# A change to a kernel

A Trainium2 kernel in raw Bass. Each change is traced through the code before it is run; then its result is given, and at the end why.

## The inputs

From the reference program:

~~~python
kernel_name = 'mk_seq_preln_d4_jaxref_r8_61da82'
~~~

The reference program's inputs, by name, type and shape:

~~~text
L0_attn_x: float32 [4, 512, 128]
L0_attn_Wq: float32 [128, 128]
L0_attn_Wk: float32 [128, 128]
L0_attn_Wv: float32 [256, 128]
L0_attn_Wg: float32 [256, 128]
L0_attn_Wgk1: float32 [32, 128]
L0_attn_Wgk2: float32 [128, 32]
L0_attn_bgk2: float32 [128]
L0_attn_Wout: float32 [128, 256]
L0_attn_rms_w: float32 [64]
L0_ffn_w_gate: float32 [16, 128]
L0_ffn_w1_e: float32 [16, 64, 128]
L0_ffn_w3_e: float32 [16, 64, 128]
L0_ffn_w2_e: float32 [16, 128, 64]
L0_ffn_w1_s: float32 [128, 128]
L0_ffn_w3_s: float32 [128, 128]
L0_ffn_w2_s: float32 [128, 128]
L1_attn_q_a: float32 [16, 128, 64]
L1_attn_q_b: float32 [16, 64, 8]
L1_attn_k_a: float32 [16, 128, 64]
L1_attn_k_b: float32 [16, 64, 8]
L1_attn_v_w: float32 [128, 128]
L1_attn_v_b: float32 [128]
L1_attn_o_w: float32 [128, 128]
L1_attn_o_b: float32 [128]
L1_ffn_up: float32 [8, 256, 128]
L1_ffn_gate: float32 [8, 256, 128]
L1_ffn_down: float32 [8, 128, 256]
L1_ffn_router: float32 [8, 128]
L1_ffn_w_up_s: float32 [256, 128]
L1_ffn_w_gate_s: float32 [256, 128]
L1_ffn_w_down_s: float32 [128, 256]
L2_attn_ln1_g: float32 [128]
L2_attn_ln1_b: float32 [128]
L2_attn_ln2_g: float32 [128]
L2_attn_ln2_b: float32 [128]
L2_attn_ca_sub_w: float32 [2, 384, 128]
L2_attn_ca_Wl_w: float32 [1, 2]
L2_attn_ca_W_w: float32 [384, 128]
L2_attn_ca_B_w: float32 [384, 128]
L2_attn_ca_sub_b: float32 [2, 384]
L2_attn_ca_Wl_b: float32 [1, 2]
L2_attn_ca_W_b: float32 [384]
L2_attn_ca_B_b: float32 [384]
L2_attn_cp_sub_w: float32 [2, 128, 128]
L2_attn_cp_Wl_w: float32 [1, 2]
L2_attn_cp_W_w: float32 [128, 128]
L2_attn_cp_B_w: float32 [128, 128]
L2_attn_cp_sub_b: float32 [2, 128]
L2_attn_cp_Wl_b: float32 [1, 2]
L2_attn_cp_W_b: float32 [128]
L2_attn_cp_B_b: float32 [128]
L2_attn_cf_sub_w: float32 [2, 512, 128]
L2_attn_cf_Wl_w: float32 [1, 2]
L2_attn_cf_W_w: float32 [512, 128]
L2_attn_cf_B_w: float32 [512, 128]
L2_attn_cf_sub_b: float32 [2, 512]
L2_attn_cf_Wl_b: float32 [1, 2]
L2_attn_cf_W_b: float32 [512]
L2_attn_cf_B_b: float32 [512]
L2_attn_cm_sub_w: float32 [2, 128, 512]
L2_attn_cm_Wl_w: float32 [1, 2]
L2_attn_cm_W_w: float32 [128, 512]
L2_attn_cm_B_w: float32 [128, 512]
L2_attn_cm_sub_b: float32 [2, 128]
L2_attn_cm_Wl_b: float32 [1, 2]
L2_attn_cm_W_b: float32 [128]
L2_attn_cm_B_b: float32 [128]
L2_ffn_w1_w: float32 [512, 128]
L2_ffn_w1_s: float32 [512]
L2_ffn_w2_w: float32 [512, 128]
L2_ffn_w2_s: float32 [512]
L2_ffn_h1_w: float32 [512, 512]
L2_ffn_h1_s: float32 [512]
L2_ffn_h2_w: float32 [512, 512]
L2_ffn_h2_s: float32 [512]
L2_ffn_w3_w: float32 [128, 512]
L2_ffn_w3_s: float32 [128]
L3_attn_Wq: float32 [1024, 128]
L3_attn_bq: float32 [1024]
L3_attn_Wk: float32 [1024, 128]
L3_attn_bk: float32 [1024]
L3_attn_Wv: float32 [1024, 128]
L3_attn_bv: float32 [1024]
L3_attn_Wo: float32 [128, 1024]
L3_attn_bo: float32 [128]
L3_ffn_wg: float32 [128, 8]
L3_ffn_w1: float32 [8, 128, 512]
L3_ffn_b1: float32 [8, 512]
L3_ffn_w2: float32 [8, 512, 128]
L3_ffn_b2: float32 [8, 128]
~~~

## The kernel

This version passes the check below. Parts that the changes do not touch are left out, as marked.

~~~python
from contextlib import ExitStack
import concourse.bass as bass
from concourse import mybir
import numpy as np
STAGES = (0, 1, 2, 3, 4, 5, 6, 7)
ALU = mybir.AluOpType
ACT = mybir.ActivationFunctionType
AX = mybir.AxisListType
F32 = mybir.dt.float32
F32R = mybir.dt.float32r
BF16 = mybir.dt.bfloat16
U32 = mybir.dt.uint32
P = 128
B, S, D = 4, 512, 128
TPC = S // P
NT = B * TPC
# ... lines 17 to 24 left out
class Steps:
    def __init__(self, eng, sem, base, total):
        self.eng, self.sem, self.base, self.total, self.n = eng, sem, base, total, 0
# ... lines 28 to 36 left out
    def end(self):
        assert self.n == self.total, (self.sem, self.n, self.total)
class Shared:
    def __init__(self, nc, ctx, weights, extra):
# ... lines 41 to 43 left out
        self.ident = ctx.enter_context(nc.sbuf_tensor("ident", [P, P], F32))
# ... lines 45 to 53 left out
    def sem(self, name):
        s = self.sems.enter_context(self.nc.semaphore(name))
        self.fresh.append(s)
        return s
# ... lines 58 to 63 left out
        out, at = {}, 0
# ... lines 65 to 68 left out
    def spare(self, ctx, name, stage, n):
        order = list(self.weights)
        at = order.index(stage) + 1
# ... lines 72 to 75 left out
        return ctx.enter_context(self.nc.sbuf_tensor(name, [P, n], F32))[:, :]
    def gen(self, w):
        out, at = {}, 0
# ... lines 79 to 90 left out
        at = order.index(stage) + 1
        if at < len(order):
            self.load_weights(eng, order[at])
class LayerNorm:
    def __init__(self, sh, ctx, tag, ps=None, src=None, keep=None, affine=None, split=False):
# ... lines 96 to 100 left out
        self.sh, self.ps, self.keep, self.affine = sh, ps, keep, affine
        self.src = sh.x if src is None else src
        sb = lambda n, shape: ctx.enter_context(nc.sbuf_tensor(f"{tag}_{n}", shape, F32))
        sem = lambda n: sh.sem(f"{tag}_{n}")
# ... lines 105 to 113 left out
    def vector(self, dve):
# ... lines 115 to 122 left out
        for t in range(NT):
# ... lines 124 to 128 left out
            nc.vector.tensor_scalar(self.xn_tile(c, i), self.src[:, t, :], self.mv[:, t, 0:1],
                                    self.rstd[:, t:t + 1], ALU.subtract, ALU.mult).then_inc(self.s_xn, 1)
# ... lines 131 to 137 left out
    def gpsimd(self, pool, between=None):
        nc = self.sh.nc
        for c in range(B):
# ... lines 141 to 144 left out
            nc.gpsimd.tensor_scalar(self.rstd[:, ts], self.mv[:, ts, 1], LN_EPS, 1.0,
                                    ALU.add, ALU.mult).then_inc(self.s_eps, 1)
# ... lines 147 to 159 left out
    def scalar(self, act):
        nc = self.sh.nc
        for c in range(B):
            act.wait_ge(self.s_T, c + 1)
            dst, ps = self.sh.xnT[:, c * S:(c + 1) * S], self.ps[c % 2][:, :]
            if self.split:
                nc.scalar.copy(self.hi[:, c * S:(c + 1) * S], ps).then_inc(self.s_hi, 1)
# ... lines 167 to 171 left out
class SplitWeights:
# ... lines 173 to 178 left out
    def scalar(self):
        for n, piece in enumerate(self.pieces):
            self.nc.scalar.copy(self.parts[n][0][:, :], piece).then_inc(self.s_hi, 1)
# ... lines 182 to 186 left out
def ranks(nc, st, rank, s, before, gt, eq, parts=(0, 1, 2)):
# ... lines 188 to 210 left out
def gated_linear_attention(sh, stage, heads=4, dk=32, dv=64, rank=32, gate_norm=32.0, rms_eps=1e-5):
# ... lines 212 to 217 left out
    with ExitStack() as ctx:
        sb = lambda m, shape, dt=F32: ctx.enter_context(nc.sbuf_tensor(f"{tag}_{m}", shape, dt))
        sem = lambda m: sh.sem(f"{tag}_{m}")
        bank = lambda m, n=1: ctx.enter_context(nc.psum_tensor(f"{tag}_{m}", [P, n, S], F32))
        odd = [bank(f"odd_jobs{i}")[:, 0, :] for i in range(2)]
# ... lines 223 to 263 left out
        last = halves[1] + ["y"]
# ... lines 265 to 292 left out
        def _(pool):
# ... lines 294 to 313 left out
            def weigh_gate(c, r, uses):
                pool.wait_ge(s_gates, (c + 1) * TPC)
                nc.gpsimd.tensor_tensor(gate[:, :, :].rearrange("p i (h e) -> p (i h) e", h=heads),
                                        gate[:, :, :].rearrange("p i (h e) -> p (i h) e", h=heads),
                                        w["rms_w"].unsqueeze(1).broadcast_to([P, TPC * heads, dv]), MUL).then_inc(s_gw, 1)
# ... lines 319 to 324 left out
        def _(pe):
# ... lines 326 to 329 left out
            def take(r, uses, job):
# ... lines 331 to 333 left out
                return odd[k % 2]
# ... lines 335 to 365 left out
            def pair_round(c, n):
                for m in rounds[n]:
                    level = GLA_LEVELS.index(m) if m else 0
                    keys, queries = (zkq[:, level, :],) * 2 if m else (kT, qT)
                    for i in range(TPC):
                        at = i * P
                        for h in range(heads):
                            rows = slice(h * dk, (h + 1) * dk)
# ... lines 374 to 377 left out
                            elif m == 32:
# ... lines 379 to 398 left out
            def rest(c, r, uses):
# ... lines 400 to 402 left out
                for n in (1, 2):
                    pe.wait_ge(s_zkq, c * (NL + 2) + GLA_LEVELS.index(rounds[n][-1]) + 1)
                    pe.wait_ge(s_taken, c * 3 + n)
                    if n == 2:
                        ps = take(r, uses, "kd")
                        pe.wait_ge(s_zkq, c * (NL + 2) + NL + 1)
                        for i in range(TPC):
                            last = nc.tensor.transpose(ps[:, i * P:(i + 1) * P], zkq[:, F_LAST, i * P:(i + 1) * P],
                                                       sh.ident[:, :])
                        last.then_inc(s_kdT, 1)
                    pair_round(c, n)
            def output(c, r, uses):
                pe.wait_ge(s_og, c + 1)
                for i in range(TPC):
                    for k in range(2):
                        last = nc.tensor.transpose(ps_o[:, k, i * P:(i + 1) * P], og[:, i, k * P:(k + 1) * P], sh.ident[:, :])
# ... lines 419 to 429 left out
        def _(act):
# ... lines 431 to 437 left out
            def project(c, r, uses):
                nc.scalar.copy(xc[:, :], sh.xnT[:, cols(c)]).then_inc(s_xc, 1)
                act.wait_ge(s_proj, c * 3 + 1)
                nc.scalar.copy(gk[:, :], odd[uses["gk"] % 2][0:rank, :]).then_inc(s_gk, 1)
                act.wait_ge(s_gk, c + 1)
                freed(act, uses["gk"])
                for n, (name, dst) in enumerate((("q", qT), ("k", kT))):
                    act.wait_ge(s_proj, c * 3 + n + 2)
                    nc.scalar.activation(dst[:, :], odd[uses[name] % 2], ACT.Copy,
# ... lines 447 to 458 left out
            def decay(c, r, uses):
                act.wait_ge(s_b, c + 1)
                nc.scalar.copy(b[:, :], odd[uses["b"] % 2]).then_inc(s_bs, 1)
# ... lines 462 to 465 left out
            def output(c, r, uses):
                act.wait_ge(s_ogT, c + 1)
                for k in range(2):
                    nc.scalar.copy(ogT[:, k, :], ps_o[:, k, :]).then_inc(s_ogTs, 1)
            def rest(c, r, uses):
                for i in range(TPC):
                    act.wait_ge(s_vg, c * TPC + i + 1)
                    nc.scalar.activation(gate[:, i, :], odd[uses["vg", i] % 2][:, E:2 * E], ACT.Silu).then_inc(s_gates, 1)
# ... lines 474 to 476 left out
                nc.scalar.copy(pairs[0:64, :, :, 64:P], cut(0, 64, place[64])).then_inc(s_rect, 1)
                for k in (0, 64):
                    nc.scalar.copy(pairs[k:k + 32, :, :, k + 32:k + 64], cut(k, 32, place[32])).then_inc(s_rect, 1)
                act.wait_ge(s_kdT, c + 1)
                nc.scalar.copy(kdec[:, :, :].rearrange("p i d -> p (i d)"), odd[uses["kd"] % 2]).then_inc(s_kd, 1)
# ... lines 482 to 484 left out
                for k in range(TPC):
                    rows = slice(k * W, (k + 1) * W)
                    nc.scalar.copy(pairs[rows, :, :, rows], near[rows, :, :, :]).then_inc(s_win, 1)
            run(act, {"project": project, "decay": decay, "rest": rest}, {"states": states, "output": output})
        @block.vector
        def _(dve):
# ... lines 491 to 508 left out
            wide = lambda n: masks[:, n, :].unsqueeze(1).unsqueeze(1).broadcast_to([P, heads, TPC, W])
            low_round = lambda m: ps_a[:, :, place[m]:place[m] + TPC * W].rearrange("p h (i t) -> p h i t", i=TPC)
            by_head = lambda a: a.rearrange("p i (h e) -> p (i h) e", h=heads)
            def steps(c, sem, total, at, end):
                st = Steps(dve, sem, c * total, end)
                st.n = at
                return st
            def project(c, r, uses):
                st = steps(c, s_in, IN_STEPS, 0, 3)
                dve.wait_ge(s_z, c + 1)
                st.then(nc.vector.tensor_tensor(by_chunk(z[:, :]), by_chunk(odd[uses["z"] % 2]),
                                                w["bgk2"].unsqueeze(1).broadcast_to([P, TPC, P]), ADD))
# ... lines 521 to 527 left out
            def states(c, r, uses):
                st = steps(c, s_out, OUT_STEPS, 0, 13)
                for i in range(TPC - 1):
# ... lines 531 to 533 left out
                    for h in range(heads):
                        rows, e = slice(h * dk, (h + 1) * dk), slice(h * dv, (h + 1) * dv)
                        ps = odd[uses["S", i] % 2]
# ... lines 537 to 556 left out
            def output(c, r, uses):
                st = steps(c, s_out, OUT_STEPS, 13, OUT_STEPS)
                dve.wait_ge(s_rms, c + 1)
                st.then(nc.vector.tensor_tensor(by_head(og[:, :, :]),
                                                ps_o[:, :, :].rearrange("p k (i h e) -> p (k i h) e", h=heads, e=dv),
                                                rrms[:, :].unsqueeze(2).broadcast_to([P, TPC * heads, dv]), MUL))
# ... lines 563 to 565 left out
                nc.vector.tensor_tensor(sh.x[:, tiles(c), :], sh.x[:, tiles(c), :],
                                        odd[uses["y"] % 2].rearrange("p (t d) -> p t d", t=TPC), ADD).then_inc(s_x, 1)
# ... lines 568 to 570 left out
            def rest(c, r, uses):
                st = steps(c, s_in, IN_STEPS, 4, IN_STEPS)
                for i in range(TPC):
                    dve.wait_ge(s_gates, c * TPC + i + 1)
                    nc.vector.tensor_copy(v[:, i, :], odd[uses["vg", i] % 2][:, 0:E]).then_inc(s_vgs, 1)
                    dve.wait_ge(s_vgs, c * TPC + i + 1)
                    freed(dve, uses["vg", i])
                for n, m in enumerate(GLA_LEVELS):
# ... lines 579 to 581 left out
                    for src, half in ((kT, slice(0, m)), (qT, slice(m, 2 * m))):
# ... lines 583 to 606 left out
def route_groups(nc, st, part, s, comb, before, gt, eq, small, groups=4, top_groups=2, top=4):
# ... lines 608 to 616 left out
    masked, rank, total = region(0, e), region(1, e), region(2, 1)
# ... lines 618 to 628 left out
    if part == 2:
        wide = allowed.unsqueeze(2).broadcast_to([P, n, g])
        st.then(nc.vector.tensor_tensor(by_group(masked), by_group(s), wide, ALU.mult))
# ... lines 632 to 635 left out
    if part == 5:
        st.then(nc.vector.scalar_tensor_tensor(out=masked, in0=rank, scalar=top - 0.5, in1=s,
                                               op0=ALU.is_lt, op1=ALU.mult))
        st.then(nc.vector.tensor_reduce(total, masked, AX.X, ALU.add))
        st.then(nc.vector.tensor_scalar(total, total, 1e-6, None, ALU.add))
        st.then(nc.vector.reciprocal(total, total))
        st.then(nc.vector.tensor_tensor(comb, masked, total.broadcast_to([P, TPC, e]), ALU.mult))
ROUTE_TOP1_STEPS = (1, 2, 2, 1, 5)
ROUTE_GROUPS_STEPS = (5, 6, 3, 2, 2, 5, 5)
def routed_ffn(sh, stage, n_exp, f_exp, f_shared, score_func, route, part_steps):
    nc, w, tag = sh.nc, sh.w(stage), f"s{stage}"
    n_shared = f_shared // P
    route_steps = sum(part_steps)
    units = n_exp * f_exp // P + n_shared
    K = 3 * n_exp
    with ExitStack() as ctx:
        sb = lambda n, shape, dt=F32: ctx.enter_context(nc.sbuf_tensor(f"{tag}_{n}", shape, dt))
        sem = lambda n: sh.sem(f"{tag}_{n}")
        bank = lambda n, shape=(P, S), dt=F32: ctx.enter_context(nc.psum_tensor(f"{tag}_{n}", list(shape), dt))
# ... lines 655 to 678 left out
        before = sb("before", [P, n_exp, n_exp], BF16)
# ... lines 680 to 717 left out
        def _(pe):
# ... lines 719 to 727 left out
            with pe.Fori(0, B) as c:
                def gate_up(u):
# ... lines 730 to 732 left out
                    us = slice(u % UPP * P, (u % UPP + 1) * P)
# ... lines 734 to 781 left out
        def _(dve):
# ... lines 783 to 792 left out
            def route_part(c, part):
                st = Steps(dve, s_route, c * route_steps + sum(part_steps[:part]), part_steps[part])
# ... lines 795 to 802 left out
            with dve.Fori(0, B) as c:
                for u in range(units):
# ... lines 805 to 809 left out
                    if u < n_shared:
                        nc.vector.tensor_tensor(hidden[:, u % 2, :], silu[:, u % 2, :], ps_up[u % 2][:, :],
                                                ALU.mult).then_inc(s_hidden, 1)
                    else:
                        nc.vector.tensor_tensor(gated[:, u % 2, :], silu[:, u % 2, :], ps_up[u % 2][:, :],
                                                ALU.mult).then_inc(s_gated, 1)
                        dve.wait_ge(s_gated, c * (units - n_shared) + u - n_shared + 1)
                        nc.vector.tensor_tensor(hidden[:, u % 2, :], gated[:, u % 2, :], ps_comb[u % 2][:, :],
                                                ALU.mult).then_inc(s_hidden, 1)
                    if 1 <= u <= n_parts:
                        dve.wait_ge(s_route, c * route_steps + route_steps + sum(part_steps[:u - 1]))
# ... lines 821 to 824 left out
def ternary_ffn(sh, stage, hid=512):
    nc, w, tag = sh.nc, sh.w(stage), f"s{stage}"
    n = hid // P
    with ExitStack() as ctx:
        sb = lambda m, shape, dt=F32: ctx.enter_context(nc.sbuf_tensor(f"{tag}_{m}", shape, dt))
        sem = lambda m: sh.sem(f"{tag}_{m}")
        bank = lambda m, shape=(P, S): ctx.enter_context(nc.psum_tensor(f"{tag}_{m}", list(shape), F32))
# ... lines 832 to 866 left out
        def _(pe):
# ... lines 868 to 872 left out
            with pe.Fori(0, B) as c:
                pe.wait_ge(ln.s_hi, c + 1)
                for f in range(n):
# ... lines 876 to 878 left out
                    fs = slice(f * P, (f + 1) * P)
# ... lines 880 to 884 left out
                for i, ps, s_free, s_done in ((0, ps_a, s_h1, s_p1), (1, ps_b, s_h2, s_p2)):
                    layer = split.parts[2 + i * n:2 + (i + 1) * n]
                    for f in range(n):
                        fs = slice(f * P, (f + 1) * P)
# ... lines 889 to 934 left out
        def _(dve):
# ... lines 936 to 939 left out
            for k in range(n):
                nc.vector.tensor_tensor(w3s[:, k, :], w["w3"][:, k * D:(k + 1) * D], w["w3_s"],
                                        ALU.mult).then_inc(s_w3, 1)
# ... lines 943 to 945 left out
            with dve.Fori(0, B) as c:
                for f in range(n):
# ... lines 948 to 950 left out
                    nc.vector.scalar_tensor_tensor(out=h0[:, f, :], in0=ps_b[f % 2][:, :],
                                                   scalar=w["w2_s"][:, f:f + 1], in1=silu[:, f % 2, :],
                                                   op0=ALU.mult, op1=ALU.mult).then_inc(s_h0, 1)
# ... lines 954 to 961 left out
QUADS = H8 // 4
def causal_plan(q):
# ... lines 964 to 969 left out
    if q == -1:
        return fetch(1) + first(1) + [("maxsplit", 0), ("maxT", 0)]
    c, g = divmod(q, QUADS)
    units = first(q + 2) if q + 2 < B * QUADS else []
    plan = []
    for r in range(5):
        plan += units[2 * r:2 * r + 1]
        if c < B:
            plan.append(("exp", q, r))
        plan += units[2 * r + 1:2 * r + 2] + units[10:] * (r == 4)
        if r in (0, 1) and q + 1 < B * QUADS:
            plan.append(("maxT" if r else "maxsplit", q + 1))
        if r == 1 and q:
            plan.append(("pv", q - 1))
        if r == 2 and g == 0 and c < B:
            plan.append(("v", c))
        if r == 3 and q:
            plan.append(("turn", q - 1))
        if r == 4 and g == 0 and q:
            plan.append(("oT", c - 1))
            if c == B:
                plan.append(("y", c - 1))
        if r == 0 and g == 1 and c:
            plan.append(("y", c - 1))
        if g == 2 and r >= 2 and c + 2 < B:
            plan.append(fetch(c + 2)[r - 2])
    return plan
def causal_attention(sh, stage, ctx, ln, pa, p1, p2, po, pm, wq, wk, wv, wo, qk_bias, v_bias, o_bias, scale,
# ... lines 998 to 1001 left out
    sb = lambda m, shape, dt=F32: ctx.enter_context(nc.sbuf_tensor(f"{tag}_{m}", shape, dt))
    sem = lambda m: sh.sem(f"{tag}_{m}")
# ... lines 1004 to 1014 left out
    mT = sb("maxT", [3 * 4, S], BF16)
    pb = sb("probs_b", [P, 2, 4, 256])
    oq = sb("o_quad", [P, S])
    recip = sb("recip", [P, TPC, 4])
    o = sb("o", [P, TPC, D])
    oT = ln.xn[:, 0, :, :].rearrange("p i d -> p (i d)")
# ... lines 1021 to 1027 left out
    s_mrow = [sem(f"max_rows_loaded{i}") for i in range(2)]
# ... lines 1029 to 1031 left out
    s_rec, s_norm = sem("recip_done"), sem("o_normalised")
# ... lines 1033 to 1037 left out
    plan = [item for q in range(-2, B * QUADS + 1) for item in causal_plan(q)]
    fills = {}
    for item in plan:
        if item[0] in ("q", "k", "maxT", "v", "turn", "oT", "y"):
            fills[item] = len(fills)
    block = ctx.enter_context(nc.Block())
    @block.sync
    def _(sp):
# ... lines 1046 to 1068 left out
        def max_rows(q):
# ... lines 1070 to 1073 left out
            sp.dma_start(qs[R:R + 3, c % 2, 4 * g:4 * g + 4, :],
                         sh.scratch_max[c, 12 * g:12 * g + 12].rearrange("(k h) n -> k h n", k=3)).then_inc(s_mrow[q % 2], 16)
# ... lines 1076 to 1085 left out
    def _(pool):
# ... lines 1087 to 1105 left out
        for c in range(B):
            ts = slice(c * TPC, (c + 1) * TPC)
            nc.gpsimd.tensor_tensor(resid[:, ts, :], resid[:, ts, :],
                                    o_bias.unsqueeze(1).broadcast_to([P, TPC, D]), ALU.add).then_inc(s_bias, 1)
# ... lines 1110 to 1119 left out
        if hs is not None:
            for c in range(B):
                ts = slice(c * TPC, (c + 1) * TPC)
# ... lines 1123 to 1125 left out
    def _(pe):
# ... lines 1127 to 1131 left out
        def project(c, name):
            pe.wait_ge(s_used, fills[name, c]) if fills[name, c] else None
# ... lines 1134 to 1167 left out
        def values(q):
# ... lines 1169 to 1174 left out
            for j in range(TPC):
                at, n = {0: 0, 1: 512, 3: 896}.get(j), S - j * P
                for x in range(4):
                    prob = pb[:, q % 2, x, :] if j == 2 else pa[:, q % 2, x, at:at + n]
                    last = nc.tensor.matmul(po[32 * x:32 * x + 32, j * P:S], v32[:, j, 4 * g + x, :], prob,
                                            start=(j == 0), stop=(j == TPC - 1), skip_group_check=True)
            last.then_inc(s_pv, 1)
        def turn(q):
            pe.wait_ge(s_oq, q + 1)
            pe.wait_ge(s_used, fills["turn", q])
            for i in range(TPC):
                last = nc.tensor.transpose(pm[:, i * P:(i + 1) * P], oq[:, i * P:(i + 1) * P], sh.ident[:, :])
            last.then_inc(s_turn, 1)
        def max_transposes(q):
            pe.wait_ge(s_msplit, 5 * (q + 1))
            pe.wait_ge(s_used, fills["maxT", q])
# ... lines 1191 to 1195 left out
        def turn_out(c):
            pe.wait_ge(s_norm, 4 * (c + 1))
            pe.wait_ge(s_used, fills["oT", c])
            for i in range(TPC):
                last = nc.tensor.transpose(pm[:, i * P:(i + 1) * P], o[:, i, :], sh.ident[:, :])
            last.then_inc(s_oT, 1)
        def project_out(c):
            pe.wait_ge(s_used, fills["y", c])
            for i in range(TPC):
                last = nc.tensor.matmul(pm[:, i * P:(i + 1) * P], oT[:, i * P:(i + 1) * P], wo, start=True, stop=True)
            last.then_inc(s_y, 1)
        for item in plan:
            if item[0] in ("q", "k", "v"):
                project(item[1], item[0])
            elif item[0] == "max":
# ... lines 1211 to 1214 left out
            elif item[0] == "maxT":
                max_transposes(item[1])
            elif item[0] == "exp":
                if item[2] == 0:
                    pe.wait_ge(s_mrow[item[1] % 2], 16 * (item[1] // 2 + 1))
                scores_less_max(*item[1:])
            elif item[0] == "pv":
                values(item[1])
            elif item[0] == "turn":
                turn(item[1])
            elif item[0] == "oT":
                turn_out(item[1])
            elif item[0] == "y":
                project_out(item[1])
    @block.scalar
    def _(act):
        before_scalar(act)
        for item in plan:
            if item[0] in ("q", "k"):
# ... lines 1234 to 1236 left out
                elif d:
# ... lines 1238 to 1243 left out
            elif item[0] == "maxT":
# ... lines 1245 to 1248 left out
                nc.scalar.copy(mT[:, :], pm[0:12, 0:S // 2].bitcast(BF16)).then_inc(s_mT, 1)
                act.wait_ge(s_mT, q + 1)
                act.sem_inc(s_used, 1)
            elif item[0] == "exp":
# ... lines 1253 to 1259 left out
            elif item[0] == "pv":
# ... lines 1261 to 1264 left out
                nc.scalar.copy(oq[:, :], po[:, :]).then_inc(s_oq, 1)
            elif item[0] == "oT":
                act.wait_ge(s_oT, item[1] + 1)
                nc.scalar.copy(oT, pm[:, :]).then_inc(s_oTs, 1)
# ... lines 1269 to 1271 left out
    def _(dve):
        before_vector(dve)
        resid = sh.x if hs is None else hs
        for item in plan:
# ... lines 1276 to 1289 left out
            elif item == ("split", 0):
# ... lines 1291 to 1295 left out
            elif item[0] == "max":
# ... lines 1297 to 1303 left out
            elif item[0] == "maxsplit":
# ... lines 1305 to 1313 left out
            elif item[0] == "turn":
# ... lines 1315 to 1318 left out
                nc.vector.reciprocal(recip[:, :, :], quad[:, :, :, HD8]).then_inc(s_rec, 1)
                dve.wait_ge(s_rec, q + 1)
                if g == 0 and c >= 1:
                    dve.wait_ge(s_oT, c)
                nc.vector.tensor_tensor(
                    o[:, :, 32 * g:32 * g + 32].rearrange("p t (x d) -> p t x d", x=4), quad[:, :, :, 0:HD8],
                    recip[:, :, :].unsqueeze(3).broadcast_to([P, TPC, 4, HD8]), ALU.mult).then_inc(s_norm, 1)
                dve.wait_ge(s_norm, q + 1)
                dve.sem_inc(s_used, 1)
            elif item[0] == "y":
# ... lines 1329 to 1331 left out
                ts = slice(d * TPC, (d + 1) * TPC)
# ... lines 1333 to 1336 left out
def low_rank_attention(sh, stage):
    nc, w, tag = sh.nc, sh.w(stage), f"s{stage}"
    R = 64
    with ExitStack() as ctx:
        bank = lambda m, shape=(P, S): ctx.enter_context(nc.psum_tensor(f"{tag}_{m}", list(shape), F32))
        p1 = [bank(f"for_max{i}") for i in range(2)]
        p2 = [bank(f"scores{i}", (P, 1024)) for i in range(2)]
        po, pm = bank("pv"), bank("odd_jobs")
# ... lines 1345 to 1348 left out
        def factors_tensor(pe):
            for k in range(2):
                rows = slice(k * R, (k + 1) * R)
# ... lines 1352 to 1358 left out
        def factors_scalar(act):
            for k in range(2):
                act.wait_ge(s_prod, k + 1)
                nc.scalar.copy(weff[:, k, :], p2[k][:, 0:D]).then_inc(s_weff, 1)
# ... lines 1363 to 1368 left out
        causal_attention(sh, stage, ctx, ln, pa, p1, p2, po, pm, weff[:, 0, :], weff[:, 1, :], w["v"], w["o"], None,
# ... lines 1370 to 1373 left out
def generated_attention(sh, stage):
    nc, w, tag = sh.nc, sh.w(stage), f"s{stage}"
    width = sum(n for _, n in L2_SEGMENTS)
    with ExitStack() as ctx:
        bank = lambda m, shape=(P, S): ctx.enter_context(nc.psum_tensor(f"{tag}_{m}", list(shape), F32))
        sem = lambda m: sh.sem(f"{tag}_{m}")
        p1 = [bank(f"for_max{i}") for i in range(2)]
        p2 = [bank(f"scores{i}", (P, 1024)) for i in range(2)]
        po, pm = bank("pv"), bank("odd_jobs")
# ... lines 1383 to 1392 left out
        def params_vector(dve):
# ... lines 1394 to 1397 left out
            nc.vector.tensor_tensor(w["sub0"], w["sub0"], W, ALU.mult).then_inc(s_gen, 1)
# ... lines 1399 to 1424 left out
        causal_attention(sh, stage, ctx, ln, pa, p1, p2, po, pm, ca[:, 0:D], ca[:, D:2 * D], ca[:, 2 * D:3 * D],
# ... lines 1426 to 1428 left out
def generated_mlp(sh, stage, hid=512):
# ... lines 1430 to 1432 left out
    with ExitStack() as ctx:
        sb = lambda m, shape, dt=F32: ctx.enter_context(nc.sbuf_tensor(f"{tag}_{m}", shape, dt))
        sem = lambda m: sh.sem(f"{tag}_{m}")
        bank = lambda m, shape=(P, S): ctx.enter_context(nc.psum_tensor(f"{tag}_{m}", list(shape), F32))
# ... lines 1437 to 1445 left out
        def _(pool):
            ln.gpsimd(pool)
            for c in range(B):
                ts = slice(c * TPC, (c + 1) * TPC)
                nc.gpsimd.tensor_tensor(sh.x[:, ts, :], sh.x[:, ts, :],
                                        gen["cm_b"].unsqueeze(1).broadcast_to([P, TPC, D]), ALU.add).then_inc(s_bias, 1)
# ... lines 1452 to 1489 left out
def generated_block(sh, stage):
    nc = sh.nc
    with ExitStack() as ctx:
        sh.hs = ctx.enter_context(nc.sbuf_tensor("hs", [P, NT, D], F32))
        generated_attention(sh, stage)
        generated_mlp(sh, stage)
def full_plan(pairs):
    plan = [("proj", g, k) for g in range(2) for k in range(2)]
    plan += [("max", 0, j) for j in range(TPC)] + [("maxT", 0)] + [("v", 0, u) for u in range(2 * TPC)]
    total = B * pairs
    for g in range(total + 1):
# ... lines 1501 to 1515 stand in the diff
    SLOTS = 3
    with ExitStack() as ctx:
        sb = lambda m, shape, dt=F32: ctx.enter_context(nc.sbuf_tensor(f"{tag}_{m}", shape, dt))
        sem = lambda m: sh.sem(f"{tag}_{m}")
        bank = lambda m, n=1: ctx.enter_context(nc.psum_tensor(f"{tag}_{m}", [P, n, S], F32))
        pj = [bank(f"odd_jobs{i}")[:, 0, :] for i in range(2)]
        p1, p2 = bank("for_max", 2), bank("scores", 2)
        po = [bank(f"pv{i}")[:, 0, :] for i in range(2)]
        ln = LayerNorm(sh, ctx, tag, [p2[:, i, :] for i in range(2)])
        hi = [sb(f"{m}_hi", [P, SLOTS, S], F32R) for m in "qk"]
        lo = [sb(f"{m}_lo", [P, SLOTS, S], F32R) for m in "qk"]
# ... lines 1527 to 1552 stand in the diff
            what = item[0]
            if what == "proj":
                return s_lo, 2 * item[1] + item[2] + 1
# ... lines 1556 to 1564 stand in the diff
        @block.sync
        def _(sp):
            sh.load_next(sp, stage)
        @block.gpsimd
        def _(pool):
            nc.gpsimd.memset(ones[:, :], 1.0).then_inc(s_const, 1)
            nc.gpsimd.memset(pick[:, :].bitcast(F32), 0.0).then_inc(s_const, 1)
            nc.gpsimd.memset(negmax[:, :, :, :], 0.0).then_inc(s_const, 1)
            pool.wait_ge(s_const, 3)
            for x in range(2):
                nc.gpsimd.memset(pick[x * dh:x * dh + 1, :].bitcast(F32), 1.0).then_inc(s_const, 1)
                pool.wait_ge(s_const, 4 + x)
# ... lines 1577 to 1580 left out
            for c in range(B):
                ts = slice(c * TPC, (c + 1) * TPC)
                nc.gpsimd.tensor_tensor(sh.x[:, ts, :], sh.x[:, ts, :],
                                        bo[:, :].unsqueeze(1).broadcast_to([P, TPC, D]), ALU.add).then_inc(s_bias, 1)
            for g in range(B * PAIRS):
# ... lines 1586 to 1594 left out
                nc.gpsimd.tensor_tensor(acc[:, g % 2, :, :], added[:, 0, :, :], added[:, 1, :, :],
                                        ALU.add).then_inc(s_acc, 1)
        @block.tensor
        def _(pe):
            pe.wait_ge(sh.wsem[stage], 16)
            ln.tensor(pe)
            for k in range(PAIRS):
                last = nc.tensor.matmul(po[0][:, 0:D], w["bv"][:, k:k + 1].broadcast_to([P, P]),
# ... lines 1603 to 1607 left out
            def odd_bank(item):
                k = fills[item]
                if k >= 2:
                    pe.wait_ge(*emptied(odd[k - 2]))
                return pj[k % 2]
            for item in plan:
                what = item[0]
                if what == "proj":
                    _, g, k = item
                    c, n = divmod(g, PAIRS)
                    ps = odd_bank(item)
                    nc.tensor.matmul(ps, w["w" + "qk"[k]][:, n * P:(n + 1) * P], sh.xnT[:, c * S:(c + 1) * S],
                                     start=True, stop=True).then_inc(s_proj, 1)
                elif what == "v":
                    _, c, u = item
                    i, half = divmod(u, 2)
                    ps = odd_bank(item)
                    nc.tensor.matmul(ps, sh.xnT[:, c * S + i * P:c * S + (i + 1) * P], w["wv"][:, half * S:(half + 1) * S],
                                     start=True, stop=True).then_inc(s_v, 1)
                elif what == "max":
# ... lines 1628 to 1632 left out
                    for x in range(2):
                        rows = slice(x * dh, (x + 1) * dh)
# ... lines 1635 to 1637 left out
                elif what == "maxT":
                    g = item[1]
                    ps = odd_bank(item)
                    pe.wait_ge(s_neg, TPC * (g + 1))
                    for j in range(TPC):
                        last = nc.tensor.transpose(ps[:, j * P:(j + 1) * P],
                                                   negmax[:, j, :, :].rearrange("p x r -> p (x r)"), sh.ident[:, :])
                    last.then_inc(s_maxT, 1)
                elif what == "sc":
                    _, g, j = item
                    at, slot = slice(j * P, (j + 1) * P), g % SLOTS
                    if j == 0:
                        pe.wait_ge(s_lo, 2 * g + 2)
                        pe.wait_ge(s_mrow, g + 1)
                    if g or j:
                        pe.wait_ge(s_exp, TPC * g + j)
                    for part in range(4):
                        for x in range(2):
                            rows = slice(x * dh, (x + 1) * dh)
# ... lines 1657 to 1662 left out
                elif what == "pv":
                    _, g, j = item
                    c, n = divmod(g, PAIRS)
                    pe.wait_ge(s_exp, TPC * g + j + 1)
                    if j == 0 and n == 0:
                        pe.wait_ge(s_vs, NV * (c + 1))
                    if j == 0 and g >= 2:
                        pe.wait_ge(s_norm, g - 1)
                    for x in range(2):
                        last = nc.tensor.matmul(po[g % 2][x * dh:(x + 1) * dh, :],
                                                v[:, c % 2, j, (2 * n + x) * dh:(2 * n + x + 1) * dh],
                                                probs[:, g % 2, j, x, :], start=(j == 0), stop=(j == TPC - 1))
                    if j == TPC - 1:
                        last.then_inc(s_pv, 1)
                elif what == "sum":
# ... lines 1678 to 1696 stand in the diff
                    pe.wait_ge(s_norm, PAIRS * (c + 1))
                    for n in range(PAIRS):
                        last = nc.tensor.matmul(ps[:, 0:D], oT[:, n, i * P:(i + 1) * P], w["wo"][:, n * D:(n + 1) * D],
                                                start=(n == 0), stop=(n == PAIRS - 1))
                    last.then_inc(s_y, 1)
        @block.scalar
        def _(act):
            act.wait_ge(sh.wsem[stage], 16)
            ln.scalar(act)
            for item in plan:
                what = item[0]
                if what == "proj":
                    _, g, k = item
                    n = g % PAIRS
                    act.wait_ge(s_proj, 2 * g + k + 1)
                    nc.scalar.activation(hi[k][:, g % SLOTS, :], pj[fills[item] % 2], ACT.Identity,
                                         bias=w["b" + "qk"[k]][:, n:n + 1]).then_inc(s_hi, 1)
                elif what == "maxT":
# ... lines 1715 to 1732 stand in the diff
                    act.wait_ge(s_v, NV * c + u + 1)
                    if c >= 2 and u == 0:
                        act.wait_ge(s_pv, PAIRS * (c - 1))
                    nc.scalar.copy(v[:, c % 2, i, half * S:(half + 1) * S], pj[fills[item] % 2]).then_inc(s_vs, 1)
                elif what == "sc":
                    _, g, j = item
                    act.wait_ge(s_sc, TPC * g + j + 1)
                    if j == 0 and g >= 2:
                        act.wait_ge(s_pv, g - 1)
                        act.wait_ge(s_acc, g - 1)
                    nc.scalar.activation(probs[:, g % 2, j, :, :], p2[:, :, :], ACT.Exp, scale=dh ** -0.5).then_inc(s_exp, 1)
        @block.vector
        def _(dve):
# ... lines 1746 to 1748 left out
            nc.vector.tensor_tensor(bo[:, :], po[0][:, 0:D], w["bo"], ALU.add).then_inc(s_bo, 1)
            dve.wait_ge(s_const, 5)
            for item in plan:
                what = item[0]
                if what == "proj":
                    _, g, k = item
                    n = g % PAIRS
                    dve.wait_ge(s_hi, 2 * g + k + 1)
                    nc.vector.scalar_tensor_tensor(out=lo[k][:, g % SLOTS, :], in0=pj[fills[item] % 2],
                                                   scalar=w["b" + "qk"[k]][:, n:n + 1],
                                                   in1=hi[k][:, g % SLOTS, :].bitcast(F32),
                                                   op0=ALU.add, op1=ALU.subtract).then_inc(s_lo, 1)
                elif what == "max":
                    _, g, j = item
                    dve.wait_ge(s_max, TPC * g + j + 1)
# ... lines 1764 to 1784 stand in the diff
                    dve.wait_ge(s_y, t + 1)
                    dve.wait_ge(s_bias, c + 1)
                    nc.vector.tensor_tensor(sh.x[:, t, :], sh.x[:, t, :], pj[fills[item] % 2][:, 0:D],
                                            ALU.add).then_inc(s_x, 1)
def dispatched_ffn(sh, stage, n_exp=8, hid=512, top=2):
    nc, w, tag = sh.nc, sh.w(stage), f"s{stage}"
    cap = top * (-(-T // n_exp))
    slots = n_exp * cap
    U = top * NT
    n_up, n_slot = hid // P, cap // P
    assert cap == S
    GROUP = 4
    with ExitStack() as ctx:
        sb = lambda m, shape, dt=F32: ctx.enter_context(nc.sbuf_tensor(f"{tag}_{m}", shape, dt))
        sem = lambda m: sh.sem(f"{tag}_{m}")
        bank = lambda m: ctx.enter_context(nc.psum_tensor(f"{tag}_{m}", [P, S], F32))
# ... lines 1801 to 1818 left out
        ones = sb("ones", [P, P], BF16)
        before = sb("before", [P, n_exp, n_exp])
# ... lines 1821 to 1831 left out
        total = sb("gate_sum", [P, NT])
# ... lines 1833 to 1883 left out
        def _(pool):
            nc.gpsimd.memset(ones[:, :], 1.0).then_inc(s_const, 1)
# ... lines 1886 to 1912 left out
        def _(pe):
# ... lines 1914 to 1925 left out
            nc.tensor.matmul(ps_count[:, U * n_exp:], ones[:, :], flat, start=True, stop=True).then_inc(s_count, 1)
            def turn(e):
# ... lines 1928 to 1930 left out
                for i in range(n_slot):
                    last = nc.tensor.transpose(ps_t[e % 2][:, i * P:(i + 1) * P], rows[:, e % 3, i, 0:D], sh.ident[:, :])
# ... lines 1933 to 1963 left out
        def _(act):
# ... lines 1965 to 1968 left out
            for e in range(n_exp):
# ... lines 1970 to 1972 left out
                nc.scalar.copy(rowsT[:, e % 2, :], ps_t[e % 2][:, :]).then_inc(s_rowsT, 1)
# ... lines 1974 to 1981 left out
        def _(dve):
# ... lines 1983 to 1991 left out
            wide = lambda a: a.unsqueeze(2).broadcast_to([P, a.shape[1], n_exp])
            per_e = lambda a: a.unsqueeze(1).broadcast_to([P, U, n_exp])
            twice = lambda a: a.unsqueeze(1).broadcast_to([P, top] + a.shape[1:])
# ... lines 1995 to 2000 left out
            st.then(nc.vector.reciprocal(stat[:, :], stat[:, :]))
            st.then(nc.vector.tensor_tensor(probs[:, :, :], probs[:, :, :], wide(stat[:, :]), ALU.mult))
# ... lines 2003 to 2011 left out
            for k in range(top):
                st.did(nc.vector.tensor_tensor(picked[:, k * NT:(k + 1) * NT, :], chosen[:, k * NT:(k + 1) * NT, :],
                                               probs[:, :, :], ALU.mult))
            st.wait()
            st.then(nc.vector.tensor_reduce(gate[:, :], picked[:, :, :], AX.X, ALU.add))
            st.then(nc.vector.tensor_tensor(total[:, :], gate[:, 0:NT], gate[:, NT:], ALU.add))
            st.then(nc.vector.reciprocal(total[:, :], total[:, :]))
            for k in range(top):
                st.did(nc.vector.tensor_tensor(gate[:, k * NT:(k + 1) * NT], gate[:, k * NT:(k + 1) * NT], total[:, :],
                                               ALU.mult))
# ... lines 2022 to 2032 left out
            st.then(nc.vector.tensor_tensor(picked[:, :, :], picked[:, :, :], chosen[:, :, :], ALU.mult))
            st.then(nc.vector.tensor_reduce(loc[:, :], picked[:, :, :], AX.X, ALU.add))
            st.then(nc.vector.tensor_tensor(picked[:, :, :], chosen[:, :, :], per_e(base[:, :]), ALU.mult))
# ... lines 2036 to 2040 left out
            st.did(nc.vector.tensor_tensor(gate[:, :], gate[:, :], valid[:, :], ALU.mult))
            st.then(nc.vector.tensor_tensor(where[:, :], where[:, :], spare[:, :], ALU.subtract))
            st.then(nc.vector.tensor_tensor(where[:, :], where[:, :], valid[:, :], ALU.mult))
# ... lines 2044 to 2048 left out
            n_first = upto[:, k, NT + NT - 1, :].unsqueeze(2).broadcast_to([P, n_exp, n_slot])
            at.then(nc.vector.tensor_tensor(second[:, :, :], slot[:, :].unsqueeze(1).broadcast_to([P, n_exp, n_slot]),
                                            n_first, ALU.is_ge))
            at.then(nc.vector.tensor_scalar(second[:, :, :], second[:, :, :], float(T), None, ALU.mult))
            dve.wait_ge(s_w2, 32)
            for e in range(n_exp):
# ... lines 2055 to 2060 left out
                nc.vector.tensor_tensor(y[:, e % 2, :, :], ps_y[e % 2][:, :].rearrange("p (t d) -> p t d", t=n_slot),
                                        b2[:, e * D:(e + 1) * D].unsqueeze(1).broadcast_to([P, n_slot, D]),
                                        ALU.add).then_inc(s_y, 1)
            at.end()
            for n, u in enumerate(g * GROUP + i for g in groups for i in range(GROUP)):
# ... lines 2066 to 2069 left out
                nc.vector.scalar_tensor_tensor(out=sh.x[:, u % NT, :], in0=back[:, u, :], scalar=gate[:, u:u + 1],
                                               in1=sh.x[:, u % NT, :], op0=ALU.mult, op1=ALU.add).then_inc(s_x, 1)
ROUTE_DISPATCH_STEPS = 36
def program(nc, x_in, weights, extra, out):
    with ExitStack() as ctx:
        sh = Shared(nc, ctx, weights, extra)
        sem = lambda n: ctx.enter_context(nc.semaphore(n))
        s_x, s_zero, s_id, s_half, s_out = (sem("x_loaded"), sem("ident_cleared"), sem("ident_made"),
                                            sem("mhalf_made"), sem("x_stored"))
        with nc.Block() as block:
# ... lines 2080 to 2087 left out
            def _(pool):
                nc.gpsimd.memset(sh.mhalf[:, :], -0.5).then_inc(s_half, 1)
                for n, m in enumerate((sh.ident, sh.identb)):
# ... lines 2091 to 2123 left out
def _rows(v):
    import numpy as np
    return np.broadcast_to(v.reshape(1, -1), (P, v.size))
# ... lines 2127 to 2176 left out
def kernel(**inputs):
# ... lines 2178 to 2184 left out
    for stage in STAGES:
# ... lines 2186 to 2192 left out
        packed = np.zeros((P, sum(v.shape[1] for _, v in parts)), np.float32)
        at, table = 0, []
# ... lines 2195 to 2203 left out
~~~

## The check

Each version is built for the chip and then run in the instruction-level simulator with its race detector on. The run must end, and the outputs must be finite and agree with the reference within bounds. A version can fail by a data race, a semaphore race, a deadlock, NaN or inf, wrong values, a read of memory that it has not written, or a refusal by the build. The simulator fills memory that was never written with NaN and refuses most reads of bytes that still belong to an earlier tile.

## Change 1, to the kernel above

~~~diff
--- before.py
+++ after.py
@@ -1501,15 +1501,16 @@
         c, n = divmod(g, pairs)
         now, nxt, nxt2, prev = g < total, g + 1 < total, g + 2 < total, g > 0
         v = [("v", c + 1, 2 * (n - 2) + i) for i in range(2)] if now and c + 1 < B and 2 <= n < 6 else []
-        o = [("out", c - 1, i) for i in range(TPC)] if now and c and n == 1 else []
+        o = [("out", c - 1, i) for i in range(TPC)] if now and c and n == 2 else []
+        r = [("recip", g - 2, j) for j in range(TPC)] if g > 1 else []
         plan += [("sc", g, 0)] * now + [("max", g + 1, 0)] * nxt + [("pv", g - 1, 0)] * prev
-        plan += [("norm", g - 2)] * (g > 1) + [("max", g + 1, 1)] * nxt
-        plan += [("sc", g, 1)] * now + [("pv", g - 1, 1)] * prev + [("max", g + 1, 2)] * nxt + v[0:1] + o[0:2]
-        plan += [("sc", g, 2)] * now + [("max", g + 1, 3)] * nxt + [("pv", g - 1, 2)] * prev
-        plan += [("proj", g + 2, 0)] * nxt2 + [("sum", g - 1)] * prev + o[2:3]
+        plan += r[0:1] + [("max", g + 1, 1)] * nxt + o[0:1]
+        plan += [("sc", g, 1)] * now + [("pv", g - 1, 1)] * prev + r[1:2] + [("max", g + 1, 2)] * nxt + v[0:1] + o[1:2]
+        plan += [("sc", g, 2)] * now + r[2:3] + [("max", g + 1, 3)] * nxt + [("pv", g - 1, 2)] * prev
+        plan += [("proj", g + 2, 0)] * nxt2 + v[1:2] + o[2:3]
         plan += [("maxT", g + 1)] * nxt + o[3:4] + [("sc", g, 3)] * now + [("proj", g + 2, 1)] * nxt2
-        plan += [("bc", g - 1)] * prev + [("pv", g - 1, 3)] * prev + v[1:2]
-    return plan + [("norm", total - 1)] + [("out", B - 1, i) for i in range(TPC)]
+        plan += r[3:4] + [("sum", g - 1)] * prev + [("pv", g - 1, 3)] * prev + [("norm", g - 2)] * (g > 1)
+    return plan + [("recip", total - 1, j) for j in range(TPC)] + [("norm", total - 1)] + [("out", B - 1, i) for i in range(TPC)]
 def full_attention(sh, stage, heads=16, dh=64):
     nc, w, tag = sh.nc, sh.w(stage), f"s{stage}"
     PAIRS, NV = heads // 2, 2 * TPC
@@ -1527,26 +1528,25 @@
         v = sb("v", [P, 2, TPC, heads * dh])
         negmax = sb("negmax", [P, TPC, 2, dh])
         mrow, pick = sb("max_rows", [P, 2, S], F32R), sb("pick_max_rows", [P, P], F32R)
-        ones = sb("ones", [P, 1])
+        ones = sb("ones", [P, dh])
         probs = sb("probs", [P, 2, TPC, 2, S])
         added = sb("probs_added", [P, 2, 2, S])
         acc = sb("probs_sum", [P, 2, 2, S])
-        recip, rwide = sb("recip", [P, TPC, 2]), sb("recip_wide", [P, TPC, 2, dh])
-        rrow = sb("recip_rows", [P, 2, S])
+        recip = sb("recip", [P, S])
         bo = sb("bo", [P, D])
         oT = sh.spare(ctx, f"{tag}_oT", stage, PAIRS * S).rearrange("p (k n) -> p k n", n=S)
         s_const = sem("constants_made")
         s_proj, s_hi, s_lo = sem("qk_projected"), sem("hi_done"), sem("lo_done")
         s_v, s_vs = sem("v_projected"), sem("v_in_sbuf")
         s_max, s_neg, s_maxT = sem("scores_for_max"), sem("max_done"), sem("max_transposed")
-        s_mrow, s_wide = sem("max_rows_ready"), sem("recip_wide_ready")
+        s_mrow = sem("max_rows_ready")
         s_sc, s_exp, s_pv = sem("scores_less_max"), sem("probs_ready"), sem("pv_done")
         s_added, s_acc, s_sum = sem("probs_added_up"), sem("probs_sum_ready"), sem("sums_ready")
-        s_rec, s_bc, s_rrow, s_norm = sem("recip_done"), sem("recip_turned"), sem("recip_rows_ready"), sem("o_normalised")
+        s_rec, s_norm = sem("recip_done"), sem("o_normalised")
         s_y, s_x, s_bias = sem("y_summed"), sem("x_updated"), sem("o_bias_added")
         s_bvo, s_bo = sem("bv_projected"), sem("bo_ready")
         plan = full_plan(PAIRS)
-        odd = [item for item in plan if item[0] in ("proj", "maxT", "sum", "bc", "v", "out")]
+        odd = [item for item in plan if item[0] in ("proj", "maxT", "sum", "v", "out")]
         fills = {item: k for k, item in enumerate(odd)}
         block = ctx.enter_context(nc.Block())
         def emptied(item):
@@ -1556,9 +1556,7 @@
             if what == "maxT":
                 return s_mrow, item[1] + 1
             if what == "sum":
-                return s_rec, item[1] + 1
-            if what == "bc":
-                return s_rrow, item[1] + 1
+                return s_rec, TPC * (item[1] + 1)
             if what == "v":
                 return s_vs, NV * item[1] + item[2] + 1
             return s_x, TPC * item[1] + item[2] + 1
@@ -1678,19 +1676,10 @@
                     g = item[1]
                     ps = odd_bank(item)
                     pe.wait_ge(s_acc, g + 1)
-                    for j in range(TPC):
-                        for x in range(2):
-                            last = nc.tensor.matmul(ps[:, 2 * j + x:2 * j + x + 1], acc[:, g % 2, x, j * P:(j + 1) * P],
-                                                    ones[:, :], start=True, stop=True)
+                    for x in range(2):
+                        last = nc.tensor.matmul(ps[x * dh:(x + 1) * dh, :], ones[:, :], acc[:, g % 2, x, :],
+                                                start=True, stop=True)
                     last.then_inc(s_sum, 1)
-                elif what == "bc":
-                    g = item[1]
-                    ps = odd_bank(item)
-                    pe.wait_ge(s_wide, g + 1)
-                    for j in range(TPC):
-                        last = nc.tensor.transpose(ps[:, j * P:(j + 1) * P],
-                                                   rwide[:, j, :, :].rearrange("p x r -> p (x r)"), sh.ident[:, :])
-                    last.then_inc(s_bc, 1)
                 elif what == "out":
                     _, c, i = item
                     ps = odd_bank(item)
@@ -1715,18 +1704,6 @@
                     g = item[1]
                     act.wait_ge(s_maxT, g + 1)
                     nc.scalar.copy(mrow[:, g % 2, :], pj[fills[item] % 2]).then_inc(s_mrow, 1)
-                elif what == "sum":
-                    g = item[1]
-                    act.wait_ge(s_rec, g + 1)
-                    if g:
-                        act.wait_ge(s_bc, g)
-                    nc.scalar.copy(rwide[:, :, :, :], recip[:, :, :].unsqueeze(3).broadcast_to([P, TPC, 2, dh])).then_inc(s_wide, 1)
-                elif what == "bc":
-                    g = item[1]
-                    act.wait_ge(s_bc, g + 1)
-                    if g >= 2:
-                        act.wait_ge(s_norm, g - 1)
-                    nc.scalar.copy(rrow[:, g % 2, :], pj[fills[item] % 2]).then_inc(s_rrow, 1)
                 elif what == "v":
                     _, c, u = item
                     i, half = divmod(u, 2)
@@ -1764,21 +1741,21 @@
                     if j == 0 and g:
                         dve.wait_ge(s_maxT, g)
                     nc.vector.tensor_reduce(negmax[:, j, :, 0], p1[:, :, :], AX.X, ALU.max, negate=True).then_inc(s_neg, 1)
-                elif what == "sum":
-                    g = item[1]
+                elif what == "recip":
+                    _, g, j = item
+                    at = slice(j * P, (j + 1) * P)
                     dve.wait_ge(s_sum, g + 1)
                     if g:
-                        dve.wait_ge(s_wide, g)
-                    nc.vector.reciprocal(recip[:, :, :], pj[fills[item] % 2][:, 0:2 * TPC].rearrange(
-                        "p (j x) -> p j x", x=2)).then_inc(s_rec, 1)
+                        dve.wait_ge(s_norm, g)
+                    nc.vector.reciprocal(recip[:, at], pj[fills["sum", g] % 2][:, at]).then_inc(s_rec, 1)
                 elif what == "norm":
                     g = item[1]
                     c, n = divmod(g, PAIRS)
                     dve.wait_ge(s_pv, g + 1)
-                    dve.wait_ge(s_rrow, g + 1)
+                    dve.wait_ge(s_rec, TPC * (g + 1))
                     if c and n == 0:
                         dve.wait_ge(s_y, TPC * c)
-                    nc.vector.tensor_tensor(oT[:, n, :], po[g % 2], rrow[:, g % 2, :], ALU.mult).then_inc(s_norm, 1)
+                    nc.vector.tensor_tensor(oT[:, n, :], po[g % 2], recip[:, :], ALU.mult).then_inc(s_norm, 1)
                 elif what == "out":
                     _, c, i = item
                     t = c * TPC + i
~~~

### Trace

1. The diff, hunk by hunk.
- `full_plan`: `out` moves from `n == 1` to `n == 2`. Four `("recip", g - 2, j)` items per pair appear. `sum(g-1)` moves to the end of iteration g, `bc` is gone, `norm(g-2)` moves to the end, and `v[1:2]` moves before `o[2:3]`.
- Buffers: `ones` becomes [P, 64], `recip` becomes [P, S]; `rwide` and `rrow` go.
- Semaphores: `s_wide`, `s_bc`, `s_rrow` go; `odd` loses `bc`.
- `emptied("sum")` becomes `s_rec, TPC * (g + 1)`.
- TensorE `sum`: two matmuls with `ones[:, :]` stationary, output [64, 512] on each partition half of `pj`. The `bc` transposes go.
- ScalarE: the `sum` and `bc` branches go.
- VectorE: the `recip` branch does one 128-column reciprocal per item and increments `s_rec`; `norm` waits `s_rec` and reads `recip`.

2. Operands of the new matmuls. Stationary `ones` is [128, 64], moving `acc[:, g % 2, x, :]` is [128, 512], and the output is [64, 512] fp32, exactly one 2 KiB bank, starting at partition 0 or 64. The Trainium skill's PSUM page limits one matmul output to one bank, which holds. The two halves lie in different quadrants, so `start=True` on the second clears no bits of the first. `memset(ones[:, :], 1.0)` covers the wider tensor, since it names the whole tile. The form is legal and gives each column sum on all 64 rows.

3. `norm` arithmetic. `po[g % 2]` holds head x on rows 64x to 64x+63, and `recip` holds 1/sum in the same rows and columns. Multiplying [128, 512] by [128, 512] matches. `recip` is single-buffered: `recip(g, j)` with g > 0 waits `s_norm >= g`, so norm(g-1) has read it. That reuse is closed.

4. Waits that go with the removed blocks. `s_wide` and `s_bc` ordered only `rwide` and its transposes; `s_rrow` ordered `rrow`. `norm` replaces `s_rrow` by `dve.wait_ge(s_rec, TPC * (g + 1))`, i.e. 4 for g = 0, met by the four `recip` increments. No reader of the removed buffers stands in the printed lines.

5. Bank rotation. Every odd fill k calls `odd_bank`, and for k >= 2 TensorE executes `pe.wait_ge(*emptied(odd[k - 2]))`. After a `sum` fill, one more fill can be issued; the second one stops until all four `recip` items of that pair have incremented `s_rec`. Question: does each engine's plan order allow those four recips before that second fill is needed?

6. Iteration g = 1 by hand (c = 0, n = 1). `v` and `o` are empty, and `r` is empty because g > 1 is false. Odd fills in order: proj(3,0), maxT(2), proj(3,1), sum(0). sum(0) needs the bank of maxT(2): `s_mrow >= 3`, given by ScalarE's `maxT` copy in the same iteration. It also needs `s_acc >= 1` from GpSimd, after the four exponentials of pair 0. Nothing in the printed lines blocks it. Call sum(0) fill k.

7. Iteration g = 2 (c = 0, n = 2). `v` = [v(1,0), v(1,1)], `o` is empty as c = 0, and `r` = recip(0,0..3). The plan reads: sc(2,0), max(3,0), pv(1,0), recip(0,0), max(3,1), sc(2,1), pv(1,1), recip(0,1), max(3,2), v(1,0), sc(2,2), recip(0,2), max(3,3), pv(1,2), proj(4,0), v(1,1), maxT(3), sc(2,3), proj(4,1), recip(0,3), sum(1), pv(1,3), norm(0).
Odd fills after sum(0): v(1,0) = k+1, proj(4,0) = k+2.

8. TensorE in that iteration. v(1,0) waits for proj(3,1), that is `s_lo >= 8`, supplied by VectorE in iteration 1. proj(4,0) calls `odd_bank` before its matmul, with `odd[k]` = sum(0), so it waits `s_rec >= TPC * (0 + 1)` = 4.

9. VectorE in that iteration. recip(0,0), recip(0,1), recip(0,2) wait `s_sum >= 1`, which sum(0) gave; g = 0 skips the `s_norm` wait. They bring `s_rec` to 3. The next VectorE item after max(3,3) is proj(4,0), with `dve.wait_ge(s_hi, 2 * g + k + 1)`, which is `s_hi >= 9`. recip(0,3), the only source of the fourth increment, comes later in VectorE's list, after proj(4,0) and also after proj(4,1).

10. ScalarE. `s_hi` reaches 9 only with proj(4,0)'s `activation`, which follows `act.wait_ge(s_proj, 9)`. `s_proj` reaches 9 only with TensorE's matmul for proj(4,0), which stands behind the `s_rec >= 4` wait. The cycle is: TensorE waits for `s_rec` = 4, VectorE must first pass `s_hi >= 9`, ScalarE must first pass `s_proj >= 9`, and TensorE must first issue proj(4,0).

11. Is there another path to `s_rec`? The only increment in the printed lines is the `recip` branch, one per item. The engines run the same `plan` in program order with blocking waits, so VectorE cannot reach recip(0,3) early. Could the max work let it past? max(3,3) precedes proj(4,0) on both engines, so it does not help. The cycle holds on every schedule.

12. A middle trip without `v` or `out`, e.g. g = 6: fills after sum(4) are proj(8,0) and then maxT(7), which waits for `s_rec >= 20`. recip(4,3) follows proj(8,1) on VectorE, and TensorE issues proj(8,1) only after maxT(7). The same kind of cycle would recur there.

13. Remaining places. `out` at n == 2 needs `s_norm >= 8 * (c + 1)`: norm for the last pair of chunk c stands at the end of the iteration with n = 1, so the data exists by then. oT's reuse wait is `s_y >= TPC * c` in norm with n == 0, which stands at the end of the n = 2 iteration, after all four `out` items. Both close by plan order. The final tail recip, norm, out is unreachable behind the block.

14. Weighing. Operands, buffer reuse and arithmetic come out sound. The fault is the position of `r[3:4]` behind the proj items, while `emptied` for `sum` demands all four recips. It is certain at iteration g = 2 on any timing, and no earlier race or bad read shows in the printed lines. The forecast is a hang with TensorE at `s_rec >= 4`, VectorE at `s_hi >= 9` and ScalarE at `s_proj >= 9`.

Verdict before the run: it deadlocks (chance of passing: 3 in 100).

### Result

The version deadlocked.

~~~text
DeadlockException: Deadlock detected!
simulate(): machine quiescent with 22 timeline(s) still parked — deadlock:
  core 0 I-11480: parked on SemWait { wait: SyncWait { sync_type: semaphore, id: 196, ant_name: Some("s6_probs_ready"), wait_mode: sem_ge_imm, wait_value: Some(12), wait_reg: None }, receive_overhead_ns: 35 }
  core 0 I-11996: parked on SemWait { wait: SyncWait { sync_type: semaphore, id: 191, ant_name: Some("s6_recip_done"), wait_mode: sem_ge_imm, wait_value: Some(4), wait_reg: None }, receive_overhead_ns: 29 }
  core 0 I-14558: parked on SemWait { wait: SyncWait { sync_type: semaphore, id: 206, ant_name: Some("s6_qk_projected"), wait_mode: sem_ge_imm, wait_value: Some(9), wait_reg: None }, receive_overhead_ns: 8 }
[cut]
~~~

## Trying a fix

Steps 8 to 10 found it: `s6_recip_done` at 4 is TensorE's wait, `s6_qk_projected` at 9 ScalarE's; `s6_probs_ready` at 12 is likely GpSimd's, and VectorE's entry is cut. Moving only `r[3:4]` leaves chunks with `out` stuck: their second fill is `v[0:1]`, ahead of `r[2:3]`.

~~~diff
--- before.py
+++ after.py
@@ -1506,9 +1506,9 @@
         plan += [("sc", g, 0)] * now + [("max", g + 1, 0)] * nxt + [("pv", g - 1, 0)] * prev
         plan += r[0:1] + [("max", g + 1, 1)] * nxt + o[0:1]
-        plan += [("sc", g, 1)] * now + [("pv", g - 1, 1)] * prev + r[1:2] + [("max", g + 1, 2)] * nxt + v[0:1] + o[1:2]
-        plan += [("sc", g, 2)] * now + r[2:3] + [("max", g + 1, 3)] * nxt + [("pv", g - 1, 2)] * prev
+        plan += [("sc", g, 1)] * now + [("pv", g - 1, 1)] * prev + r[1:2] + [("max", g + 1, 2)] * nxt + r[2:4] + v[0:1] + o[1:2]
+        plan += [("sc", g, 2)] * now + [("max", g + 1, 3)] * nxt + [("pv", g - 1, 2)] * prev
         plan += [("proj", g + 2, 0)] * nxt2 + v[1:2] + o[2:3]
         plan += [("maxT", g + 1)] * nxt + o[3:4] + [("sc", g, 3)] * now + [("proj", g + 2, 1)] * nxt2
-        plan += r[3:4] + [("sum", g - 1)] * prev + [("pv", g - 1, 3)] * prev + [("norm", g - 2)] * (g > 1)
+        plan += [("sum", g - 1)] * prev + [("pv", g - 1, 3)] * prev + [("norm", g - 2)] * (g > 1)
     return plan + [("recip", total - 1, j) for j in range(TPC)] + [("norm", total - 1)] + [("out", B - 1, i) for i in range(TPC)]
 def full_attention(sh, stage, heads=16, dh=64):
~~~

Between `sum` and the fourth `recip` at most `o[0:1]` is now filled, so VectorE reaches all four reciprocals on work that TensorE issues before its `s_rec` wait. The tail order already holds. `s_norm` still guards `recip`, and the item and increment counts stay. The remaining risk is a fault that the hang hid, in left-out waits such as those around `acc`; the printed ones close, so a pass is likely. Chance of passing: 88 in 100.

The patched version passed the check.

The run confirms that placing all four `recip` items before a pair's second fill ends the hang; the patched version was not run on a chip. It cures the fault, giving up the spread of the last two reciprocals. "their second fill is `v[0:1]`" is false for the last chunk, where `c + 1 < B` empties `v` and that fill is `o[1:2]`. GpSimd's wait and the waits around `acc` were guesses at left-out lines.

## Why change 1 failed

The deciding rule comes from the code: `odd_bank` executes `pe.wait_ge(*emptied(odd[k - 2]))`, and `emptied` for a `sum` fill now returns `s_rec, TPC * (item[1] + 1)`. Before the change, VectorE took its one reciprocal at the `sum` item itself, ahead of every later fill in the shared plan.

A chip would hang too (not run): the waits cannot be satisfied, and the Trainium skill's page on debugging hangs lists that as a cause.

The trace in hindsight. The forecast of a deadlock was right, and steps 8 to 10 decided it. Two of the three predicted waits are printed; VectorE's `s_hi >= 9` is not among them. Step 4 has a false sentence: it says that `s_wide` and `s_bc` ordered only `rwide` and its transposes. The old `dve.wait_ge(s_wide, g)` also kept the next pair's reciprocal from overwriting `recip` before ScalarE had read it, and `s_rrow` also released the bank of `bc`. Neither matters here: `dve.wait_ge(s_norm, g)` now guards `recip`, as step 3 says, and the `bc` fill is gone. Recounted and holding: `s_mrow` 3 in step 6, `s_lo` 8 in step 8, and `s_rec` 20 at maxT(7) in step 12, whose recurrence was not reached, since the stall comes first. Step 6's "after the four exponentials of pair 0" rests on GpSimd lines left out. Step 13's order of `out` and `norm` stands unchanged in the patched version.

To carry over. When a plan list shared by several engines is reordered or a bank's release is split into several items, list the fills after that bank's fill and check that every releasing item precedes, on its own engine, any item that depends on the next fill of the same bank (here the second of them) or on work queued behind that fill.
